# A change to a kernel

A Trainium2 kernel in raw Bass. Each change is traced through the code before it is run; then its result is given, and at the end why.

## The inputs

From the reference program:

~~~python
kernel_name = 'mk_xattn_ffn_d1_seqx_r8_f4d3d4'
~~~

The reference program's inputs, by name, type and shape:

~~~text
x: float32 [64, 64, 256]
ctx_512: float32 [64, 64, 64]
L0_xattn_Wq: float32 [2048, 256]
L0_xattn_w_kc_q: float32 [16, 128, 192]
L0_xattn_w_kc_kv: float32 [16, 128, 64]
L0_xattn_W_qr: float32 [16, 192, 64]
L0_xattn_W_kr: float32 [16, 64, 64]
L0_xattn_Wo: float32 [256, 2048]
L0_ffn_w1: float32 [1024, 256]
L0_ffn_w2: float32 [256, 1024]
~~~

## The kernel

This version passes the check below. Parts that the changes do not touch are left out, as marked.

~~~python
from contextlib import ExitStack
import numpy as np
import concourse.bass as bass
from concourse import mybir
F32 = mybir.dt.float32
F32R = mybir.dt.float32r
BF16 = mybir.dt.bfloat16
I32 = mybir.dt.int32
ALU = mybir.AluOpType
ACT = mybir.ActivationFunctionType
AX = mybir.AxisListType
P = 128
B, S, D = 64, 64, 256
L, DC = 64, 64
H, K = 16, 128
DCQ, R = 192, 64
F = 1024
HP = H // 2
KC = D // P
FC = F // P
NT = B * S // P
BB = 4
NB = B // BB
TB = BB * S
SLOTS = HP * 2
MAGIC = 1.5 * 2.0 ** 23
EPS_LN = 1e-5
EPS_Q = 1e-5
EPS_N = 1e-12
GT = 4
NG = NT // GT
GR = 4
GB = 4
QR = 8
QC = 16
NEWTON = 3
RSQRT_OPS = 3 * NEWTON + 2
PRE = RSQRT_OPS + 5
KR = 8
YR = 4
GB = 4
LAST = NT + 10
NORM_STEPS = RSQRT_OPS + 3
def build(nc, x, kv, wq, wk_t, wqr, wkr_t, wkv, wo_t, w1_t, w2_t, consts, out):
    with ExitStack() as ctx:
        place = [(nc.sbuf_base + 63) // 64 * 64]
        def sb(name, shape, dt, at=None):
            size = int(np.prod(shape[1:])) * (2 if dt == BF16 else 4)
            where = place[0] if at is None else at[0]
            assert where + size <= nc.sbuf_top, name
            t = nc.alloc_sbuf_tensor_at(name, list(shape), dt, offset=where)
            (place if at is None else at)[0] = where + (size + 63) // 64 * 64
            return t
# ... lines 54 to 64 left out
        mv = sb("mv", [P, NT, 2], F32)
        rstd = sb("rstd", [P, NT], F32)
        nmean = sb("nmean", [P, NT], F32)
        xsum = sb("xsum", [P, NT], F32)
        c1 = sb("c1", [P, NT], F32)
        nw = [sb(f"nw{i}", [P, NT], F32) for i in range(4)]
        fw = [sb(f"fw{i}", [P, 4], F32) for i in range(3)]
        gm, c2 = [sb(n, [P, NT], F32) for n in ("gm", "c2")]
        stat, amax, scl = [sb(n, [P, NB + 2, 4], F32) for n in ("stat", "amax", "scl")]
        least, wfactor = [sb(n, [P, 4], F32) for n in ("least", "wfactor")]
        level = sb("level", [P, 4], F32)
        warm = sb("warm", [P, NB], F32)
        wabs = sb("wabs", [P, 2], F32)
        wmean = sb("wmean", [P, 2], F32)
        wscale = sb("wscale", [P, 2], F32)
        base = place[0]
        at = [base]
        kvn = sb("kvn", [P, NT + 1, DC], F32, at)
        kvs = sb("kvs", [P, NT, DC], F32, at)
        kvt = sb("kvt", [P, KR, P], F32, at)
        xh = sb("xh", [P, 2, KC, TB], F32R, at)
        xl = sb("xl", [P, 2, KC, TB], F32R, at)
        xn = sb("xn", [P, 2, D], F32, at)
        shift = sb("shift", [P, 2, 512], F32R, at)
        red = sb("red", [P, 2, P], F32, at)
        free = at[0]
        at = [free]
        qf = sb("qf", [P, 2, HP, TB], F32, at)
        pe32 = sb("pe32", [P, 2, 2, 512], F32, at)
        late = at[0]
        ch = sb("ch", [P, 2, HP, P], F32R, at)
        cl = sb("cl", [P, 2, HP, P], F32R, at)
        cr = sb("cr", [P, HP, P], F32, at)
        rb = sb("rb", [P, 2, 512], F32, at)
        yc = sb("yc", [P, YR, D], F32, at)
        sqj = sb("sqj", [P, F], BF16, at)
        nmax = sb("nmax", [32, 2, 64], F32R, at)
        rs = sb("rs", [P, 2, 64], F32, at)
        ri = sb("ri", [P, 2, 64], F32, at)
        xa = sb("xa", [P, D], F32, at)
        xq = sb("xq", [P, 2, D], BF16, at)
        xqt = sb("xqt", [P, 2, KC, P], BF16, at)
        yo = sb("yo", [P, 2, D], F32, at)
        ffn = at[0]
        g = sb("g", [P, GB, F], F32, at)
        tq = sb("tq", [P, F], F32, at)
        qb = sb("qb", [P, 2, F], BF16, at)
        qt = sb("qt", [P, 2, FC, P], BF16, at)
        wo_s = sb("wo_s", [P, H, D], F32, [late])
        at = [ffn]
        wkv_s = sb("wkv_s", [P, H, DC], F32, at)
        w1_s = sb("w1_s", [P, KC, F], F32, at)
        w2_s = sb("w2_s", [P, FC, D], F32, at)
        wabs_s = sb("wabs_s", [P, F * KC], F32, at)
        at = [free]
# ... lines 120 to 130 left out
        cst = sb("cst", [P, 2 * DC + 3 * P], F32, at)
        ps = [ctx.enter_context(nc.psum_tensor(f"ps{i}", [P, 512], F32)) for i in range(4)]
        hps = [ctx.enter_context(nc.psum_tensor(f"hps{i}", [P, 1024], F32)) for i in range(2)]
        bank = [ps[0][:, :], ps[1][:, :], ps[2][:, :], ps[3][:, :],
                hps[0][:, 0:512], hps[0][:, 512:1024], hps[1][:, 0:512], hps[1][:, 512:1024]]
        QB, CB, SB, T, O = bank[0:2], bank[2:4], bank[4:6], bank[6], bank[7]
        rinv_d = nc.dram_tensor("rinv_d", [2, 2, 2, 512], F32, kind="Internal").ap()
        names = []
        names += """qr_k_loaded0 qr_k_loaded1 kr_loaded wq_loaded0 wq_loaded1 kv_loaded consts_loaded x_loaded0 x_loaded1
            x_loaded2 x_loaded3 wkv_loaded w1_loaded w2_loaded wo_loaded kv_swapped shift_rows0 shift_rows1 rinv_stored0 rinv_stored1
            rinv_spread xqt_turned0 xqt_turned1 gqt_turned0 gqt_turned1 out_stored0 out_stored1""".split()
        names += """const_set eps_set t_made t_copied d_made d_copied at_made at_act at_dve a_made a_hi a_lo_done rope_steps rope_done kvt_made
            kvt_act kvt_dve bn_stats bn_means rstd_steps""".split()
        names += """b_made b_hi_done b_lo_done w_abs_sums w_totals w_mean_steps w_rounded w_ternary""".split()
        names += """x_normed xt_made xt_hi xt_lo queries q_copied scores quad_maxima red_turned row_maxima shifted exp_done
            quad_sums rinv_steps contexts ctx_divided ctx_hi ctx_lo projected residuals x_centred x_squared x_maxima""".split()
        names += """x_scale_steps x_scaled x_rounded hidden gelu_done g_squared g_maxima
            g_scale_steps norm_steps g_scaled g_rounded products outputs kvt_turned kvt_copied""".split()
        sem = {n: ctx.enter_context(nc.semaphore(n)) for n in names}
        def at_least(e, s, value):
            if value > 0:
                e.wait_ge(s, value)
        def rsqrt(e, v, y, t, done, n):
            def step(ins):
                nonlocal n
                n = n + 1
                ins.then_inc(done, 1)
                e.wait_ge(done, n)
            step(e.tensor_scalar(t.bitcast(I32), v.bitcast(I32), 1, None, ALU.arith_shift_right))
            step(e.tensor_scalar(y.bitcast(I32), t.bitcast(I32), -1.0, float(0x5F3759DF), ALU.mult, ALU.add))
            for _ in range(NEWTON):
                step(e.scalar_tensor_tensor(out=t, in0=y, scalar=-0.5, in1=y, op0=ALU.mult, op1=ALU.mult))
                step(e.scalar_tensor_tensor(out=t, in0=t, scalar=1.0, in1=v, op0=ALU.mult, op1=ALU.mult))
                step(e.scalar_tensor_tensor(out=y, in0=t, scalar=1.5, in1=y, op0=ALU.add, op1=ALU.mult))
            return n
        XPARTS = [0, 4, 16, NT]
        XLOADS = [0, 4, 16, 24, NT]
        def statistics(dve, first, last):
            for t in range(first, last + 1):
                if t < last:
                    if t >= 4:
                        dve.wait_ge(sem["bn_means"], t - 3)
                    if t in XLOADS[:4]:
                        dve.wait_ge(sem[f"x_loaded{XLOADS.index(t)}"], 16)
                    dve.bn_stats(st6[:, t % 4, :], xs[:, t, :]).then_inc(sem["bn_stats"], 1)
                if t > first:
                    dve.wait_ge(sem["bn_stats"], t)
                    dve.bn_aggr(mv[:, t - 1, :], st6[:, (t - 1) % 4, :]).then_inc(sem["bn_means"], 1)
        def reciprocal_deviations(dve, part):
            c = slice(XPARTS[part], XPARTS[part + 1])
            n = part * (RSQRT_OPS + 2) + 1
            dve.wait_ge(sem["bn_means"], XPARTS[part + 1])
            dve.tensor_scalar(nw[0][:, c], mv[:, c, 1], EPS_LN, None, ALU.add).then_inc(sem["rstd_steps"], 1)
            dve.wait_ge(sem["rstd_steps"], n)
            rsqrt(dve, nw[0][:, c], rstd[:, c], nw[1][:, c], sem["rstd_steps"], n)
            dve.scalar_tensor_tensor(out=nmean[:, c], in0=mv[:, c, 0], scalar=-1.0, in1=rstd[:, c], op0=ALU.mult, op1=ALU.mult).then_inc(sem["rstd_steps"], 1)
# ... lines 187 to 190 left out
        def wide(t):
            return t.unsqueeze(1).to_broadcast([P, B // 2, t.shape[-1]])
        FLOOR1 = EPS_Q * EPS_N * EPS_LN ** 0.5 / D ** 0.5 * D
        FLOOR2 = EPS_Q * EPS_N / F ** 0.5
        def tile(t):
            return 0 <= t < NT
        def turns(n):
            return range(4 * ((n + 2) // 4), 4 * ((n + 2) // 4) + 4) if n % 4 == 2 and n + 2 < NT else ()
        FOLD = [CB[0], CB[1], O, O]
        USES = [("x", 0), ("q", 0, 0), ("q", 0, 1), ("x", 1), ("q", 0, 2), ("q", 0, 3)]
# ... lines 201 to 214 left out
        def hscale(a, t):
            return a[:, t // 2, t % 2:t % 2 + 1]
        def gscale(a, t):
            return a[:, t // 2 + 2, 2 + t % 2:3 + t % 2]
        def turn_bank(*use):
            return QB[USES.index(use) % 2]
        def free_bank(pe, *use):
            n = USES.index(use)
            if n >= 2:
                kind, a, *b = USES[n - 2]
                if kind == "q":
                    pe.wait_ge(sem["q_copied"], 4 * a + b[0] + 1)
                if kind == "x":
                    pe.wait_ge(sem["xt_lo"], a + 1)
                if kind == "h":
                    pe.wait_ge(sem["gelu_done"], 2 * a + b[0] + 1)
                if kind == "k":
                    pe.wait_ge(sem["kvt_copied"], a)
        DB = [bank[4], bank[5], bank[0], bank[1]]
        AT = [bank[2], bank[3], bank[6], bank[7]]
        AB = [bank[4], bank[5], bank[1], bank[2]]
        def norm_x(pool, t):
            at_least(pool, sem["xt_made"], t // 2)
            if t in XPARTS[1:3]:
                pool.wait_ge(sem["rstd_steps"], (XPARTS.index(t) + 1) * (RSQRT_OPS + 2))
            pool.tensor_scalar(xn[:, t % 2, :], xs[:, t, :], rstd[:, t:t + 1], nmean[:, t:t + 1], ALU.mult, ALU.add).then_inc(sem["x_normed"], 1)
        def x_hi(act, k):
            act.wait_ge(sem["xt_made"], k + 1)
            at_least(act, sem["queries"], 4 * (k - 1))
            act.activation(xh[:, k % 2, :, :], turn_bank("x", k).rearrange("p (c t) -> p c t", t=TB), ACT.Copy).then_inc(sem["xt_hi"], 1)
        def x_t(pe, k):
            pe.wait_ge(sem["x_normed"], 2 * k + 2)
            free_bank(pe, "x", k)
            for c in range(KC):
                for t in range(2):
                    m = pe.transpose(turn_bank("x", k)[:, c * TB + t * P:c * TB + (t + 1) * P], xn[:, t, c * P:(c + 1) * P], ident[:, :])
            m.then_inc(sem["xt_made"], 1)
        def x_lo(dve, k):
            dve.wait_ge(sem["xt_hi"], k + 1)
            dve.tensor_tensor(xl[:, k % 2, :, :].rearrange("p c t -> p (c t)"), turn_bank("x", k),
                              xh[:, k % 2, :, :].bitcast(F32).rearrange("p c t -> p (c t)"), ALU.subtract).then_inc(sem["xt_lo"], 1)
        with nc.Block() as block:
            @block.sync
            def _(sp):
                sp.dma_start(cst[:, 0:2 * DC + 2 * P], consts[:, 0:2 * DC + 2 * P]).then_inc(sem["consts_loaded"], 16)
                sp.dma_start(kv_s[:, :, :], kv).then_inc(sem["kv_loaded"], 16)
                sp.dma_start(id_c, consts[:, 2 * DC + 2 * BB * P:]).then_inc(sem["consts_loaded"], 16)
                sp.dma_start(xs[:, 0:XLOADS[1], :], x[:, 0:XLOADS[1], :]).then_inc(sem["x_loaded0"], 16)
                sp.wait_ge(sem["rope_done"], 1)
                sp.wait_ge(sem["wq_loaded1"], 16)
                sp.dma_start(kvs[0:DC, :, :], kvn[DC:P, 0:NT, :]).then_inc(sem["kv_swapped"], 16)
                sp.dma_start(kvs[DC:P, :, :], kvn[0:DC, 0:NT, :]).then_inc(sem["kv_swapped"], 16)
            @block.gpsimd
            def _(pool):
                pool.memset(ones[:, :], 1.0).then_inc(sem["const_set"], 1)
                for k, w in ((0, D), (1, F)):
                    pool.memset(least[:, 2 * k:2 * k + 2], EPS_N ** 2 * (EPS_LN * D ** 2 if k == 0 else 1.0) / w).then_inc(sem["eps_set"], 1)
                pool.memset(level[:, 0:2], -1.0 / 127.0).then_inc(sem["eps_set"], 1)
                pool.memset(level[:, 2:4], 1.0 / 127.0).then_inc(sem["eps_set"], 1)
                pool.memset(shift[:, :, :].bitcast(F32), 0.0).then_inc(sem["const_set"], 1)
                pool.memset(red[:, :, :], 1.0).then_inc(sem["const_set"], 2)
                pool.wait_ge(sem["rstd_steps"], RSQRT_OPS + 2)
                for t in range(2):
                    norm_x(pool, t)
            @block.scalar
            def _(act):
                for hh in range(2):
                    hs = slice(hh * H // 2, (hh + 1) * H // 2)
                    done = sem[f"qr_k_loaded{hh}"]
                    act.dma_start(wqr_a[:, hs, :], wqr[0:P, hs, :]).then_inc(done, 16)
                    act.dma_start(wk_a[:, hs, :], wk_t[0:P, hs, :]).then_inc(done, 16)
                    act.dma_start(wqr_b[:, hs, :], wqr[P:DCQ, hs, :]).then_inc(done, 16)
                    act.dma_start(wk_b[:, hs, :], wk_t[P:DCQ, hs, :]).then_inc(done, 16)
                for e in range(2):
                    act.dma_start(wkr_s[R * e:R * e + R, :, :], wkr_t.rearrange("r (j e) d -> r j e d", e=2)[:, :, e, :]).then_inc(sem["kr_loaded"], 16)
                for hh in range(2):
                    hs = slice(hh * H // 2, (hh + 1) * H // 2)
                    act.dma_start(wq_s[:, hs, :], wq[:, hs, :]).then_inc(sem[f"wq_loaded{hh}"], 16)
                act.dma_start(xs[:, XLOADS[1]:XLOADS[2], :], x[:, XLOADS[1]:XLOADS[2], :]).then_inc(sem["x_loaded1"], 16)
                for q in range(4):
                    act.wait_ge(sem["t_made"], q + 1)
                    for e in range(2):
                        half = slice(R * e, R * e + R)
                        act.activation(t_s[half, 2 * q:2 * q + 2, :], bank[q][half, :].rearrange("p (j e k) -> p j e k", e=2, k=K)[:, :, e, :],
                                       ACT.Copy).then_inc(sem["t_copied"], 1)
# ... lines 300 to 315 left out
            def _(pe):
                for j in range(HP):
                    if j % 4 == 0:
                        pe.wait_ge(sem[f"qr_k_loaded{j // 4}"], 64)
                    o = bank[j // 2][:, (j % 2) * 2 * K:(j % 2 + 1) * 2 * K]
                    pair = slice(2 * j, 2 * j + 2)
                    pe.matmul(o, wqr_a[:, pair, :].rearrange("p e r -> p (e r)"), wk_a[:, pair, :].rearrange("p e k -> p (e k)"), start=True, stop=False)
                    m = pe.matmul(o, wqr_b[:, pair, :].rearrange("p e r -> p (e r)"), wk_b[:, pair, :].rearrange("p e k -> p (e k)"), start=False, stop=True)
                    if j % 2:
                        m.then_inc(sem["t_made"], 1)
                pe.wait_ge(sem["kr_loaded"], 32)
                for q in range(2):
                    pe.wait_ge(sem["t_copied"], 4 * q + 4)
                    for j in range(4):
                        for e in range(2):
                            half = slice(R * e, R * e + R)
                            m = pe.matmul(DB[2 * q + e][:, j * DC:(j + 1) * DC], t_s[half, 4 * q + j, :], wkr_s[half, 4 * q + j, :],
                                          start=True, stop=True, skip_group_check=True)
                            if j == 3:
                                m.then_inc(sem["d_made"], 1)
# ... lines 336 to 343 left out
                for j in range(HP):
# ... lines 345 to 351 left out
                    for e in range(2):
                        m = pe.matmul(AT[j // 2][DC * e:DC * e + DC, (j % 2) * D:(j % 2 + 1) * D], d_s[:, e, j, :], wq_s[:, 2 * j + e, :],
                                      start=True, stop=True, skip_group_check=True)
                    if j % 2:
                        m.then_inc(sem["at_made"], 1)
# ... lines 357 to 366 left out
            def _(dve):
                def a_lo(q):
                    dve.wait_ge(sem["a_hi"], q + 1)
                    o = slice((q // 2) * 512, (q // 2 + 1) * 512)
                    dve.tensor_tensor(al[:, q % 2, o], AB[q], ah[:, q % 2, o].bitcast(F32), ALU.subtract).then_inc(sem["a_lo_done"], 1)
                dve.wait_ge(sem["consts_loaded"], 32)
# ... lines 373 to 378 left out
                dve.wait_ge(sem["rope_steps"], 3)
                dve.tensor_tensor(kvn[:, 0:NT, :], kvn[:, 0:NT, :], rot[:, :, :], ALU.add).then_inc(sem["rope_done"], 1)
                dve.wait_ge(sem["rope_done"], 1)
                dve.tensor_copy(kvn[:, NT, :], kvn[:, 0, :]).then_inc(sem["rope_done"], 1)
# ... lines 383 to 387 left out
                    dve.wait_ge(sem["at_made"], q + 1)
                    dve.tensor_copy(at_s[:, 2 * q:2 * q + 2, :], AT[q].rearrange("p (j d) -> p j d", d=D)).then_inc(sem["at_dve"], 1)
                for q in range(4):
                    a_lo(q)
                    if q == 1:
                        x_lo(dve, 0)
        with nc.Block() as block:
            @block.sync
            def _(sp):
                def shift_rows(u):
                    p = u % 2
                    sp.wait_ge(sem["row_maxima"], u + 1)
                    at_least(sp, sem["shifted"], 2 * (u - 1))
                    for gg in range(2):
                        sp.dma_start(shift[BB * gg:BB * gg + 2, p, :].bitcast(F32).rearrange("b (k s) -> b k s", s=32),
                                     nmax[:, p, 32 * gg:32 * gg + 32].bitcast(F32)).then_inc(sem[f"shift_rows{p}"], 16)
                def rinv_rows(u):
                    p = u % 2
                    sp.wait_ge(sem["rinv_steps"], 2 * u + 2)
                    at_least(sp, sem["rinv_spread"], 32 * (u - 1))
                    for b in range(2):
                        sp.dma_start(rinv_d[p, b, :, :].rearrange("g (k s) -> k g s", s=32),
                                     ri[64 + 16 * b:64 + 16 * b + 16, p, :].rearrange("k (g s) -> k g s", s=32)).then_inc(sem[f"rinv_stored{p}"], 16)
                def rinv_spread(u):
                    p = u % 2
                    sp.wait_ge(sem[f"rinv_stored{p}"], 32 * (u // 2 + 1))
                    at_least(sp, sem["ctx_divided"], 2 * u)
                    for half in range(2):
                        rows = rinv_d[p, :, :, :].rearrange("b g n -> (b g) n")[half:4 - half:3 - 2 * half, :]
                        sp.dma_start(rb[64 * half:64 * half + 64, :, :], rows.partition_broadcast(64)).then_inc(sem["rinv_spread"], 16)
                def turn_x(t):
                    sp.wait_ge(sem["x_rounded"], t + 1)
                    at_least(sp, sem["hidden"], 2 * (t - 1))
                    sp.dma_start_transpose(xqt[:, t % 2, :, :], xq[:, t % 2, :]).then_inc(sem[f"xqt_turned{t % 2}"], 16)
                def turn_g(t):
                    sp.wait_ge(sem["g_rounded"], t + 1)
                    at_least(sp, sem["products"], t - 1)
                    sp.dma_start_transpose(qt[:, t % 2, :, :], qb[:, t % 2, :]).then_inc(sem[f"gqt_turned{t % 2}"], 16)
                def store(t):
                    sp.wait_ge(sem["outputs"], t + 1)
                    sp.dma_start(out[:, t, :], yo[:, t % 2, :]).then_inc(sem[f"out_stored{t % 2}"], 16)
                sp.dma_start(wkv_s[:, :, :], wkv).then_inc(sem["wkv_loaded"], 16)
                sp.dma_start(wo_s[:, :, :], wo_t).then_inc(sem["wo_loaded"], 16)
                for n in range(LAST + 1):
# ... lines 432 to 436 left out
                    if tile(n):
                        shift_rows(n)
                    if n == 0:
                        sp.dma_start(w1_s[:, :, :], w1_t.rearrange("(a p) n -> p a n", p=P)).then_inc(sem["w1_loaded"], 16)
# ... lines 441 to 445 left out
                        turn_g(n - 9)
                    if tile(n - 1):
                        rinv_rows(n - 1)
                        rinv_spread(n - 1)
                    if tile(n - 11):
                        store(n - 11)
                sp.wait_ge(sem["out_stored0"], 16 * (NT // 2))
                sp.wait_ge(sem["out_stored1"], 16 * (NT // 2))
            @block.gpsimd
            def _(pool):
                def ctx_lo(u, b):
                    pool.wait_ge(sem["ctx_hi"], 2 * u + b + 1)
                    at_least(pool, sem["projected"], u - 1)
                    pool.tensor_tensor(cl[:, u % 2, :, b * S:(b + 1) * S], cr[:, :, b * S:(b + 1) * S],
                                       ch[:, u % 2, :, b * S:(b + 1) * S].bitcast(F32), ALU.subtract).then_inc(sem["ctx_lo"], 1)
                def centre(t):
                    pool.wait_ge(sem["residuals"], t + 1)
                    at_least(pool, sem["x_squared"], t - YR + 1)
                    at_least(pool, sem["x_maxima"], t - YR + 1)
                    at_least(pool, sem["x_scaled"], t - YR + 1)
                    pool.tensor_scalar(yc[:, t % YR, :], xs[:, t, :], -float(D), xsum[:, t:t + 1], ALU.mult, ALU.add).then_inc(sem["x_centred"], 1)
                def x_round(t):
                    pool.wait_ge(sem["x_scale_steps"], 2 * (t // 2 + 1))
                    at_least(pool, sem["x_rounded"], t)
                    pool.tensor_scalar(xa[:, :], yc[:, t % YR, :], c1[:, t:t + 1], MAGIC, ALU.mult, ALU.add).then_inc(sem["x_scaled"], 1)
                    pool.wait_ge(sem["x_scaled"], t + 1)
                    at_least(pool, sem[f"xqt_turned{t % 2}"], 16 * (t // 2))
                    pool.tensor_scalar(xq[:, t % 2, :], xa[:, :], 1.0, -MAGIC, ALU.mult, ALU.add).then_inc(sem["x_rounded"], 1)
                def g_round(t):
                    pool.wait_ge(sem["g_scale_steps"], 2 * (t // 2 + 1))
                    at_least(pool, sem["g_rounded"], t)
                    pool.tensor_scalar(tq[:, :], g[:, t % GB, :], c2[:, t:t + 1], MAGIC, ALU.mult, ALU.add).then_inc(sem["g_scaled"], 1)
                    pool.wait_ge(sem["g_scaled"], t + 1)
                    at_least(pool, sem[f"gqt_turned{t % 2}"], 16 * (t // 2))
                    pool.tensor_scalar(qb[:, t % 2, :], tq[:, :], 1.0, -MAGIC, ALU.mult, ALU.add).then_inc(sem["g_rounded"], 1)
                def ternary(k):
                    pool.wait_ge(sem["w_rounded"], 2 * k + 2)
                    w, q = ((w1_s, w1q), (w2_s, w2q))[k]
                    pool.tensor_scalar(q[:, :, :], w[:, :, :], 1.0, -MAGIC, ALU.mult, ALU.add).then_inc(sem["w_ternary"], 1)
                for t in range(2, 4):
                    norm_x(pool, t)
                for n in range(LAST):
                    if n % 2 == 0 and tile(n - 6):
                        x_round(n - 6)
                        x_round(n - 5)
                    if n % 2 and tile(n - 9):
                        g_round(n - 9)
                    if tile(n - 2):
                        ctx_lo(n - 2, 0)
                        ctx_lo(n - 2, 1)
                    if tile(n - 3):
                        centre(n - 3)
                    if n % 2 == 0 and tile(n + 4):
                        norm_x(pool, n + 4)
                        norm_x(pool, n + 5)
                    if n % 2 == 0 and tile(n - 9):
                        g_round(n - 9)
                    if n in (5, 7):
                        ternary(n // 2 - 2)
            @block.scalar
            def _(act):
                def q_out(k, b):
                    act.wait_ge(sem["queries"], 4 * k + b + 1)
                    at_least(act, sem["scores"], 2 * (k - 1))
                    act.activation(qf[:, k % 2, 2 * b:2 * b + 2, :], turn_bank("q", k, b).rearrange("p (h t) -> p h t", t=TB), ACT.Copy).then_inc(sem["q_copied"], 1)
                def kvt_out(m):
                    act.wait_ge(sem["kvt_turned"], m)
                    at_least(act, sem["scores"], 4 * m - 3)
                    act.activation(kvt[:, 4 * m % KR:4 * m % KR + 4, :], turn_bank("k", m).rearrange("p (i c) -> p i c", c=P), ACT.Copy).then_inc(sem["kvt_copied"], 1)
                def exp(u, b):
                    act.wait_ge(sem["shifted"], 2 * u + b + 1)
                    at_least(act, sem["contexts"], u - 1)
                    at_least(act, sem["quad_sums"], 2 * u + b - 3)
                    act.activation(pe32[:, u % 2, b, :], SB[b], ACT.Exp).then_inc(sem["exp_done"], 1)
                def ctx_hi(u, b):
                    act.wait_ge(sem["ctx_divided"], 2 * u + b + 1)
                    at_least(act, sem["projected"], u - 1)
                    act.activation(ch[:, u % 2, :, b * S:(b + 1) * S], cr[:, :, b * S:(b + 1) * S], ACT.Copy).then_inc(sem["ctx_hi"], 1)
                def square_x(t):
                    act.wait_ge(sem["x_centred"], t + 1)
                    at_least(act, sem["x_squared"], t)
                    at_least(act, sem["g_squared"], t - 4)
                    act.activation(sqj[:, 0:D], yc[:, t % YR, :], ACT.Square, scale=float(D) ** -0.5, accum_out=hscale(stat, t)).then_inc(sem["x_squared"], 1)
                def gelu(t, half):
                    act.wait_ge(sem["hidden"], 2 * t + half + 1)
                    if half == 0:
                        act.wait_ge(sem["norm_steps"], NORM_STEPS * (t // 2 + 1))
                        at_least(act, sem["g_scaled"], t - GB + 1)
                        at_least(act, sem["g_maxima"], t - GB + 1)
                        at_least(act, sem["g_squared"], t - GB + 1)
                    act.activation(g[:, t % GB, 512 * half:512 * half + 512], turn_bank("h", t, half), ACT.Gelu, scale=hscale(scl, t)).then_inc(sem["gelu_done"], 1)
                def square_g(t):
                    act.wait_ge(sem["gelu_done"], 2 * t + 2)
                    at_least(act, sem["g_squared"], t)
                    act.wait_ge(sem["x_squared"], min(t + 5, NT))
                    act.activation(sqj[:, :], g[:, t % GB, :], ACT.Square, scale=float(F) ** -0.5, accum_out=gscale(stat, t)).then_inc(sem["g_squared"], 1)
                def w_sum(k):
                    w, s = ((w1_s, "w1_loaded"), (w2_s, "w2_loaded"))[k]
                    act.wait_ge(sem[s], 16)
                    at_least(act, sem["w_abs_sums"], k)
                    act.activation(wabs_s[:, :], w[:, :, :].rearrange("p a n -> p (a n)"), ACT.Abs,
                                   accum_out=wabs[:, k:k + 1]).then_inc(sem["w_abs_sums"], 1)
                def b_hi(q):
                    act.wait_ge(sem["b_made"], q + 1)
                    act.activation(bh[:, 2 * q:2 * q + 2, :], FOLD[q].rearrange("p (h d) -> p h d", d=D), ACT.Copy).then_inc(sem["b_hi_done"], 1)
# ... lines 551 to 554 left out
                for n in range(LAST):
# ... lines 556 to 569 left out
                    if tile(n - 2):
                        ctx_hi(n - 2, 0)
                        ctx_hi(n - 2, 1)
                    if k < NB:
                        q_out(k, b + 1)
# ... lines 575 to 589 left out
            def _(pe):
                def kv_t(m):
                    free_bank(pe, "k", m)
                    for i in range(4):
                        ins = pe.transpose(turn_bank("k", m)[:, i * P:(i + 1) * P], kvn[:, 4 * m + i:4 * m + i + 2, :].rearrange("p j d -> p (j d)"), ident[:, :])
                    ins.then_inc(sem["kvt_turned"], 1)
                def queries(k, b):
                    if b == 0:
                        pe.wait_ge(sem["xt_lo"], k + 1)
                    free_bank(pe, "q", k, b)
                    for j in range(2):
                        o = turn_bank("q", k, b)[:, j * TB:(j + 1) * TB]
                        cols = slice((2 * b + j) * P, (2 * b + j + 1) * P)
                        for c in range(KC):
                            pe.matmul(o, ah[:, c, cols], xh[:, k % 2, c, :], start=(c == 0), stop=False)
                            pe.matmul(o, ah[:, c, cols], xl[:, k % 2, c, :], start=False, stop=False)
                            m = pe.matmul(o, al[:, c, cols], xh[:, k % 2, c, :], start=False, stop=(c == KC - 1))
                    m.then_inc(sem["queries"], 1)
                def scores(u):
# ... lines 609 to 611 left out
                    if u >= 3:
                        at_least(pe, sem["kvt_copied"], u // 4)
                    at_least(pe, sem["exp_done"], 2 * u)
                    for b in range(2):
                        cols = slice((u % 2) * P + b * S, (u % 2) * P + (b + 1) * S)
                        for gg in range(2):
                            src, dst = slice(64 * gg, 64 * gg + 64), slice(64 * (gg ^ b), 64 * (gg ^ b) + 64)
                            m = pe.matmul(SB[b][dst, :], kvt[src, (u - gg) % KR, b * L:(b + 1) * L], qf[src, k % 2, :, cols], start=True, stop=False, skip_group_check=True)
                    m.then_inc(sem["scores"], 1)
                def turned(u):
                    if u < NT:
                        pe.wait_ge(sem["quad_maxima"], 2 * u + 2)
                    if u >= 1:
                        pe.wait_ge(sem["quad_sums"], 2 * u)
                    at_least(pe, sem["row_maxima"], u)
                    at_least(pe, sem["rinv_steps"], 2 * (u - 2) + 1)
                    if u == 3:
                        pe.wait_ge(sem["w_abs_sums"], 2)
                        pe.matmul(T[:, 2 * P:2 * P + 2], ones[:, :], wabs[:, :], start=True, stop=True).then_inc(sem["w_totals"], 1)
                    if u == 4:
                        pe.wait_ge(sem["w_mean_steps"], 3)
                    pe.transpose(T[:, 0:P], red[:, u % 2, :], ident[:, :]).then_inc(sem["red_turned"], 1)
                def shifts(u):
                    pe.wait_ge(sem[f"shift_rows{u % 2}"], 32 * (u // 2 + 1))
                    for b in range(2):
                        pe.matmul(SB[b], em[:, b, :], shift[:, u % 2, :], start=False, stop=True, skip_group_check=True).then_inc(sem["shifted"], 1)
                def contexts(u):
                    pe.wait_ge(sem["exp_done"], 2 * u + 2)
                    at_least(pe, sem["ctx_divided"], 2 * u)
                    for b in range(2):
                        for gg in range(2):
                            src, dst = slice(64 * (gg ^ b), 64 * (gg ^ b) + 64), slice(64 * gg, 64 * gg + 64)
                            m = pe.matmul(CB[b][dst, :], (kvn, kvs)[gg][src, u, :], pe32[src, u % 2, b, :], start=True, stop=True, skip_group_check=True)
                    m.then_inc(sem["contexts"], 1)
                def project(u, half):
                    if half == 0:
                        pe.wait_ge(sem["ctx_lo"], 2 * u + 2)
                        at_least(pe, sem["outputs"], u - 7)
                        at_least(pe, sem["residuals"], u)
                    for hp in range(half * HP // 2, (half + 1) * HP // 2):
                        c_h, c_l = ch[:, u % 2, hp, :], cl[:, u % 2, hp, :]
                        pe.matmul(O[:, 0:D], c_h, bh[:, hp, :], start=(hp == 0), stop=False)
                        pe.matmul(O[:, 0:D], c_h, bl[:, hp, :], start=False, stop=False)
                        m = pe.matmul(O[:, 0:D], c_l, bh[:, hp, :], start=False, stop=(hp == HP - 1))
                    if half == 1:
                        m.then_inc(sem["projected"], 1)
                def fold_out(q):
                    if q == 3:
                        pe.wait_ge(sem["b_lo_done"], 3)
                    for j in range(2):
                        for gg in range(2):
                            h = 2 * (2 * q + j) + gg
                            m = pe.matmul(FOLD[q][gg * DC:(gg + 1) * DC, j * D:(j + 1) * D], wkv_s[:, h, :], wo_s[:, h, :], start=True, stop=True,
                                          skip_group_check=True)
                    m.then_inc(sem["b_made"], 1)
                def up(t, half):
                    pe.wait_ge(sem[f"xqt_turned{t % 2}"], 16 * (t // 2 + 1))
                    if t == 0 and half == 0:
                        pe.wait_ge(sem["w_ternary"], 1)
                    free_bank(pe, "h", t, half)
                    for c in range(KC):
                        m = pe.matmul(turn_bank("h", t, half), xqt[:, t % 2, c, :], w1q[:, c, 512 * half:512 * half + 512], start=(c == 0), stop=(c == KC - 1))
                    m.then_inc(sem["hidden"], 1)
                def down(t):
                    pe.wait_ge(sem[f"gqt_turned{t % 2}"], 16 * (t // 2 + 1))
                    pe.wait_ge(sem["residuals"], min(t + 8, NT))
                    if t == 0:
                        pe.wait_ge(sem["w_ternary"], 2)
                    at_least(pe, sem["outputs"], t)
                    for c in range(FC):
                        m = pe.matmul(O[:, D:2 * D], qt[:, t % 2, c, :], w2q[:, c, :], start=(c == 0), stop=(c == FC - 1))
                    m.then_inc(sem["products"], 1)
# ... lines 684 to 687 left out
                for n in range(LAST):
# ... lines 689 to 721 left out
                    if tile(n - 1):
                        if n == 1:
                            pe.wait_ge(sem["b_lo_done"], 2)
                            pe.wait_ge(sem["kv_swapped"], 32)
                        contexts(n - 1)
                    if tile(n - 10):
                        down(n - 10)
                    if n % 2 and tile(n - 7):
                        up(n - 7, 1)
            @block.vector
            def _(dve):
                def quadrant_max(u, b):
                    if b == 0:
                        dve.wait_ge(sem["scores"], u + 1)
                        if u == 0:
                            dve.wait_ge(sem["const_set"], 6)
                    dve.tensor_reduce(red[:, u % 2, 16 * b:16 * b + 16], SB[b].rearrange("p (k s) -> p k s", s=32), AX.X, ALU.max,
                                      apply_transpose=True).then_inc(sem["quad_maxima"], 1)
                def quadrant_sum(u, b):
                    dve.wait_ge(sem["exp_done"], 2 * u + b + 1)
                    if b == 0:
                        at_least(dve, sem["red_turned"], u)
                    dve.tensor_reduce(red[:, (u + 1) % 2, 64 + 16 * b:80 + 16 * b], pe32[:, u % 2, b, :].rearrange("p (k s) -> p k s", s=32),
                                      AX.X, ALU.add, apply_transpose=True).then_inc(sem["quad_sums"], 1)
                def row_max(u):
                    dve.wait_ge(sem["red_turned"], u + 1)
                    at_least(dve, sem[f"shift_rows{u % 2}"], 32 * (u // 2))
                    dve.tensor_reduce(nmax[:, u % 2, :].rearrange("p (g s) -> p g s", s=32),
                                      T[0:32, 0:P].rearrange("p (g a s) -> p g s a", g=2, a=2), AX.X, ALU.max, negate=True).then_inc(sem["row_maxima"], 1)
                def row_sum(u):
                    hi = slice(64, 96)
                    dve.wait_ge(sem["red_turned"], u + 2)
                    dve.tensor_reduce(rs[hi, u % 2, :].rearrange("p (g s) -> p g s", s=32),
                                      T[hi, 0:P].rearrange("p (g a s) -> p g s a", g=2, a=2), AX.X, ALU.add).then_inc(sem["rinv_steps"], 1)
                    dve.wait_ge(sem["rinv_steps"], 2 * u + 1)
                    at_least(dve, sem[f"rinv_stored{u % 2}"], 32 * (u // 2))
                    dve.reciprocal(ri[hi, u % 2, :], rs[hi, u % 2, :]).then_inc(sem["rinv_steps"], 1)
                def divide(u, b):
                    if b == 0:
                        dve.wait_ge(sem["contexts"], u + 1)
                        dve.wait_ge(sem["rinv_spread"], 32 * (u + 1))
                        at_least(dve, sem["ctx_lo"], 2 * u)
                    dve.tensor_tensor(cr[:, :, b * S:(b + 1) * S], CB[b].rearrange("p (h s) -> p h s", s=S),
                                      rb[:, b, :].rearrange("p (h s) -> p h s", s=S), ALU.mult).then_inc(sem["ctx_divided"], 1)
                def residual(t):
                    dve.wait_ge(sem["projected"], t + 1)
                    dve.scalar_tensor_tensor(out=xs[:, t, :], in0=O[:, 0:D], scalar=1.0, in1=xs[:, t, :], op0=ALU.mult, op1=ALU.add,
                                             accum_out=xsum[:, t:t + 1]).then_inc(sem["residuals"], 1)
                def x_max(t):
                    dve.wait_ge(sem["x_centred"], t + 1)
                    dve.tensor_reduce(hscale(amax, t), yc[:, t % YR, :], AX.X, ALU.max, apply_absolute_value=True).then_inc(sem["x_maxima"], 1)
                def x_scale(p):
                    c = slice(2 * p, 2 * p + 2)
                    dve.wait_ge(sem["x_maxima"], 2 * p + 2)
                    dve.scalar_tensor_tensor(out=gm[:, c], in0=amax[:, p, 0:2], scalar=FLOOR1, in1=level[:, 0:2], op0=ALU.max, op1=ALU.mult).then_inc(sem["x_scale_steps"], 1)
                    dve.wait_ge(sem["x_scale_steps"], 2 * p + 1)
                    dve.reciprocal(c1[:, c], gm[:, c]).then_inc(sem["x_scale_steps"], 1)
                def g_max(t):
                    dve.wait_ge(sem["gelu_done"], 2 * t + 2)
                    dve.tensor_reduce(gscale(amax, t), g[:, t % GB, :], AX.X, ALU.max, apply_absolute_value=True).then_inc(sem["g_maxima"], 1)
                def g_scale(p):
                    c = slice(2 * p, 2 * p + 2)
                    dve.wait_ge(sem["g_maxima"], 2 * p + 2)
                    dve.scalar_tensor_tensor(out=gm[:, c], in0=amax[:, p + 2, 2:4], scalar=FLOOR2, in1=level[:, 2:4], op0=ALU.max, op1=ALU.mult).then_inc(sem["g_scale_steps"], 1)
                    dve.wait_ge(sem["g_scale_steps"], 2 * p + 1)
                    dve.reciprocal(c2[:, c], gm[:, c]).then_inc(sem["g_scale_steps"], 1)
                def norms(j):
                    c = slice(2 if j >= NB else 0, 2 if j < 2 else 4)
                    v, r, t, m, s = fw[0][:, c], fw[1][:, c], fw[2][:, c], amax[:, j, c], scl[:, j, c]
                    done, n = sem["norm_steps"], NORM_STEPS * j
                    if j < NB:
                        dve.wait_ge(sem["x_squared"], 2 * j + 2)
                        dve.wait_ge(sem["x_maxima"], 2 * j + 2)
                    if j >= 2:
                        dve.wait_ge(sem["g_squared"], 2 * j - 2)
                        dve.wait_ge(sem["g_maxima"], 2 * j - 2)
                    at_least(dve, done, n)
                    dve.scalar_tensor_tensor(out=v, in0=stat[:, j, c], scalar=1.0, in1=least[:, c], op0=ALU.mult, op1=ALU.max).then_inc(done, 1)
                    dve.wait_ge(done, n + 1)
                    rsqrt(dve, v, r, t, done, n + 1)
                    dve.scalar_tensor_tensor(out=t, in0=r, scalar=1.0, in1=m, op0=ALU.mult, op1=ALU.mult).then_inc(done, 1)
                    dve.wait_ge(done, n + NORM_STEPS - 1)
                    dve.scalar_tensor_tensor(out=s, in0=t, scalar=EPS_Q, in1=wfactor[:, c], op0=ALU.max, op1=ALU.mult).then_inc(done, 1)
                def finish(t):
                    dve.wait_ge(sem["products"], t + 1)
                    dve.wait_ge(sem["norm_steps"], NORM_STEPS * (t // 2 + 3))
                    at_least(dve, sem[f"out_stored{t % 2}"], 16 * (t // 2))
                    dve.scalar_tensor_tensor(out=yo[:, t % 2, :], in0=O[:, D:2 * D], scalar=gscale(scl, t),
                                             in1=xs[:, t, :], op0=ALU.mult, op1=ALU.add).then_inc(sem["outputs"], 1)
                def w_means():
                    dve.wait_ge(sem["w_totals"], 1)
                    total = T[:, 2 * P:2 * P + 2]
                    dve.tensor_scalar(wmean[:, 0:2], total, 1.0 / (F * D), EPS_Q, ALU.mult, ALU.max).then_inc(sem["w_mean_steps"], 1)
                    for k in range(2):
                        dve.tensor_scalar(wfactor[:, 2 * k:2 * k + 2], total[:, k:k + 1].to_broadcast([P, 2]), 1.0 / (F * D * 127.0), EPS_Q / 127.0,
                                          ALU.mult, ALU.max).then_inc(sem["w_mean_steps"], 1)
                    dve.wait_ge(sem["w_mean_steps"], 1)
                    dve.reciprocal(wscale[:, :], wmean[:, 0:2]).then_inc(sem["w_mean_steps"], 1)
                    dve.wait_ge(sem["w_mean_steps"], 4)
                def ternary(n):
                    k, w = n // 2, (w1_s, w2_s)[n // 2]
                    if n % 2 == 0:
                        dve.tensor_scalar(w[:, :, :], w[:, :, :], wscale[:, k:k + 1], 1.0, ALU.mult, ALU.min).then_inc(sem["w_rounded"], 1)
                    else:
                        dve.wait_ge(sem["w_rounded"], n)
                        dve.tensor_scalar(w[:, :, :], w[:, :, :], -1.0, MAGIC, ALU.max, ALU.add).then_inc(sem["w_rounded"], 1)
                def b_lo(q):
                    dve.wait_ge(sem["b_hi_done"], q + 1)
                    dve.tensor_tensor(bl[:, 2 * q:2 * q + 2, :].rearrange("p h d -> p (h d)"), FOLD[q],
                                      bh[:, 2 * q:2 * q + 2, :].bitcast(F32).rearrange("p h d -> p (h d)"), ALU.subtract).then_inc(sem["b_lo_done"], 1)
# ... lines 832 to 880 left out
def _constants():
# ... lines 882 to 886 left out
    c[:, 0:DC], c[:, DC:2 * DC] = np.tile(cos, (2, 1)), np.tile(sin, (2, 1))
    for b in range(BB):
        for gg in range(2):
            at = 2 * DC + b * P + gg * 64
            c[BB * gg + b, at:at + 64] = 1
# ... lines 892 to 896 left out
def kernel(x, ctx_512, L0_xattn_Wq, L0_xattn_w_kc_q, L0_xattn_w_kc_kv, L0_xattn_W_qr, L0_xattn_W_kr, L0_xattn_Wo, L0_ffn_w1, L0_ffn_w2):
    import concourse.bacc as _bacc
    from concourse.bass_utils import run_bass_kernel_spmd as _run
    def lay(a, shape, axes):
        return np.ascontiguousarray(np.asarray(a).reshape(shape).transpose(axes))
# ... lines 902 to 915 left out
    aps = {n: nc.dram_tensor(n, a.shape, mybir.dt.from_np(a.dtype), kind="ExternalInput").ap() for n, a in ins.items()}
    aps["out"] = nc.dram_tensor("out", (P, NT, D), F32, kind="ExternalOutput").ap()
# ... lines 918 to 922 left out
~~~

## The check

Each version is built for the chip and then run in the instruction-level simulator with its race detector on. The run must end, and the outputs must be finite and agree with the reference within bounds. A version can fail by a data race, a semaphore race, a deadlock, NaN or inf, wrong values, a read of memory that it has not written, or a refusal by the build. The simulator fills memory that was never written with NaN and refuses most reads of bytes that still belong to an earlier tile. The race detector takes semaphore waits and drains, with what follows from them, as order. Queue order serves between TensorE's matmuls and transposes, except in the row-tile case below; on another engine it does not order a compute instruction's write after an earlier compute instruction's read, whatever the distance. It also counts as data races, when nothing orders them, two engines on one PSUM bank and 32-partition quadrant, reads included; two matmuls from different row tiles of one tiling mode into one bank and quadrant; and two Pool instructions in which different Q7 cores both read or both write the same 16 partitions, the cores being counted from each operand's start partition. A wait on an engine's compute instruction covers its earlier compute instructions. Most reads of SBUF or PSUM bytes last written under another tensor's name are refused, padding included.

## Change 1, to the kernel above

~~~diff
--- before.py
+++ after.py
@@ -77,6 +77,7 @@
         wabs = sb("wabs", [P, 2], F32)
         wmean = sb("wmean", [P, 2], F32)
         wscale = sb("wscale", [P, 2], F32)
+        minus = sb("minus", [P, 64], F32)
         base = place[0]
         at = [base]
         kvn = sb("kvn", [P, NT + 1, DC], F32, at)
@@ -98,7 +99,7 @@
         rb = sb("rb", [P, 2, 512], F32, at)
         yc = sb("yc", [P, YR, D], F32, at)
         sqj = sb("sqj", [P, F], BF16, at)
-        nmax = sb("nmax", [32, 2, 64], F32R, at)
+        nmax = sb("nmax", [P, 2, 64], F32R, at)
         rs = sb("rs", [P, 2, 64], F32, at)
         ri = sb("ri", [P, 2, 64], F32, at)
         xa = sb("xa", [P, D], F32, at)
@@ -143,7 +144,7 @@
             kvt_act kvt_dve bn_stats bn_means rstd_steps""".split()
         names += """b_made b_hi_done b_lo_done w_abs_sums w_totals w_mean_steps w_rounded w_ternary""".split()
         names += """x_normed xt_made xt_hi xt_lo queries q_copied scores quad_maxima red_turned row_maxima shifted exp_done
-            quad_sums rinv_steps contexts ctx_divided ctx_hi ctx_lo projected residuals x_centred x_squared x_maxima""".split()
+            quad_sums row_sums row_inverses contexts ctx_divided ctx_hi ctx_lo projected residuals x_centred x_squared x_maxima""".split()
         names += """x_scale_steps x_scaled x_rounded hidden gelu_done g_squared g_maxima
             g_scale_steps norm_steps g_scaled g_rounded products outputs kvt_turned kvt_copied""".split()
         sem = {n: ctx.enter_context(nc.semaphore(n)) for n in names}
@@ -271,6 +272,7 @@
                     pool.memset(least[:, 2 * k:2 * k + 2], EPS_N ** 2 * (EPS_LN * D ** 2 if k == 0 else 1.0) / w).then_inc(sem["eps_set"], 1)
                 pool.memset(level[:, 0:2], -1.0 / 127.0).then_inc(sem["eps_set"], 1)
                 pool.memset(level[:, 2:4], 1.0 / 127.0).then_inc(sem["eps_set"], 1)
+                pool.memset(minus[:, :], -1.0).then_inc(sem["eps_set"], 1)
                 pool.memset(shift[:, :, :].bitcast(F32), 0.0).then_inc(sem["const_set"], 1)
                 pool.memset(red[:, :, :], 1.0).then_inc(sem["const_set"], 2)
                 pool.wait_ge(sem["rstd_steps"], RSQRT_OPS + 2)
@@ -400,14 +402,14 @@
                     at_least(sp, sem["shifted"], 2 * (u - 1))
                     for gg in range(2):
                         sp.dma_start(shift[BB * gg:BB * gg + 2, p, :].bitcast(F32).rearrange("b (k s) -> b k s", s=32),
-                                     nmax[:, p, 32 * gg:32 * gg + 32].bitcast(F32)).then_inc(sem[f"shift_rows{p}"], 16)
+                                     nmax[64:96, p, 32 * gg:32 * gg + 32].bitcast(F32)).then_inc(sem[f"shift_rows{p}"], 16)
                 def rinv_rows(u):
                     p = u % 2
-                    sp.wait_ge(sem["rinv_steps"], 2 * u + 2)
+                    sp.wait_ge(sem["row_inverses"], u + 1)
                     at_least(sp, sem["rinv_spread"], 32 * (u - 1))
                     for b in range(2):
                         sp.dma_start(rinv_d[p, b, :, :].rearrange("g (k s) -> k g s", s=32),
-                                     ri[64 + 16 * b:64 + 16 * b + 16, p, :].rearrange("k (g s) -> k g s", s=32)).then_inc(sem[f"rinv_stored{p}"], 16)
+                                     ri[16 * b:16 * b + 16, p, :].rearrange("k (g s) -> k g s", s=32)).then_inc(sem[f"rinv_stored{p}"], 16)
                 def rinv_spread(u):
                     p = u % 2
                     sp.wait_ge(sem[f"rinv_stored{p}"], 32 * (u // 2 + 1))
@@ -458,6 +460,11 @@
                     at_least(pool, sem["projected"], u - 1)
                     pool.tensor_tensor(cl[:, u % 2, :, b * S:(b + 1) * S], cr[:, :, b * S:(b + 1) * S],
                                        ch[:, u % 2, :, b * S:(b + 1) * S].bitcast(F32), ALU.subtract).then_inc(sem["ctx_lo"], 1)
+                def row_inverse(u):
+                    hi = slice(0, 32)
+                    pool.wait_ge(sem["row_sums"], u + 1)
+                    at_least(pool, sem[f"rinv_stored{u % 2}"], 32 * (u // 2))
+                    pool.tensor_tensor(ri[hi, u % 2, :], rs[hi, u % 2, :], minus[hi, :], ALU.pow).then_inc(sem["row_inverses"], 1)
                 def centre(t):
                     pool.wait_ge(sem["residuals"], t + 1)
                     at_least(pool, sem["x_squared"], t - YR + 1)
@@ -490,6 +497,8 @@
                         x_round(n - 5)
                     if n % 2 and tile(n - 9):
                         g_round(n - 9)
+                    if tile(n - 1):
+                        row_inverse(n - 1)
                     if tile(n - 2):
                         ctx_lo(n - 2, 0)
                         ctx_lo(n - 2, 1)
@@ -624,7 +633,7 @@
                     if u >= 1:
                         pe.wait_ge(sem["quad_sums"], 2 * u)
                     at_least(pe, sem["row_maxima"], u)
-                    at_least(pe, sem["rinv_steps"], 2 * (u - 2) + 1)
+                    at_least(pe, sem["row_sums"], u - 1)
                     if u == 3:
                         pe.wait_ge(sem["w_abs_sums"], 2)
                         pe.matmul(T[:, 2 * P:2 * P + 2], ones[:, :], wabs[:, :], start=True, stop=True).then_inc(sem["w_totals"], 1)
@@ -735,27 +744,25 @@
                         dve.wait_ge(sem["scores"], u + 1)
                         if u == 0:
                             dve.wait_ge(sem["const_set"], 6)
-                    dve.tensor_reduce(red[:, u % 2, 16 * b:16 * b + 16], SB[b].rearrange("p (k s) -> p k s", s=32), AX.X, ALU.max,
+                    dve.tensor_reduce(red[:, u % 2, 64 + 16 * b:80 + 16 * b], SB[b].rearrange("p (k s) -> p k s", s=32), AX.X, ALU.max,
                                       apply_transpose=True).then_inc(sem["quad_maxima"], 1)
                 def quadrant_sum(u, b):
                     dve.wait_ge(sem["exp_done"], 2 * u + b + 1)
                     if b == 0:
                         at_least(dve, sem["red_turned"], u)
-                    dve.tensor_reduce(red[:, (u + 1) % 2, 64 + 16 * b:80 + 16 * b], pe32[:, u % 2, b, :].rearrange("p (k s) -> p k s", s=32),
+                    dve.tensor_reduce(red[:, (u + 1) % 2, 16 * b:16 * b + 16], pe32[:, u % 2, b, :].rearrange("p (k s) -> p k s", s=32),
                                       AX.X, ALU.add, apply_transpose=True).then_inc(sem["quad_sums"], 1)
                 def row_max(u):
                     dve.wait_ge(sem["red_turned"], u + 1)
                     at_least(dve, sem[f"shift_rows{u % 2}"], 32 * (u // 2))
-                    dve.tensor_reduce(nmax[:, u % 2, :].rearrange("p (g s) -> p g s", s=32),
-                                      T[0:32, 0:P].rearrange("p (g a s) -> p g s a", g=2, a=2), AX.X, ALU.max, negate=True).then_inc(sem["row_maxima"], 1)
+                    dve.tensor_reduce(nmax[64:96, u % 2, :].rearrange("p (g s) -> p g s", s=32),
+                                      T[64:96, 0:P].rearrange("p (g a s) -> p g s a", g=2, a=2), AX.X, ALU.max, negate=True).then_inc(sem["row_maxima"], 1)
                 def row_sum(u):
-                    hi = slice(64, 96)
+                    hi = slice(0, 32)
                     dve.wait_ge(sem["red_turned"], u + 2)
+                    at_least(dve, sem["row_inverses"], u - 1)
                     dve.tensor_reduce(rs[hi, u % 2, :].rearrange("p (g s) -> p g s", s=32),
-                                      T[hi, 0:P].rearrange("p (g a s) -> p g s a", g=2, a=2), AX.X, ALU.add).then_inc(sem["rinv_steps"], 1)
-                    dve.wait_ge(sem["rinv_steps"], 2 * u + 1)
-                    at_least(dve, sem[f"rinv_stored{u % 2}"], 32 * (u // 2))
-                    dve.reciprocal(ri[hi, u % 2, :], rs[hi, u % 2, :]).then_inc(sem["rinv_steps"], 1)
+                                      T[hi, 0:P].rearrange("p (g a s) -> p g s a", g=2, a=2), AX.X, ALU.add).then_inc(sem["row_sums"], 1)
                 def divide(u, b):
                     if b == 0:
                         dve.wait_ge(sem["contexts"], u + 1)
~~~

### Trace

1. The hunks, in order.
 - A new `minus` `[P, 64]` F32 (256 bytes per partition) sits before `base`.
 - `nmax` goes from 32 to P partitions.
 - `rinv_steps` is replaced by `row_sums` and `row_inverses`.
 - Pool gains a memset of `minus` that increments `eps_set`.
 - `shift_rows` reads `nmax[64:96]`. `rinv_rows` waits on `row_inverses` and reads `ri[16*b:16*b+16]`.
 - Pool gains `row_inverse(u)`, a two-tensor `ALU.pow`, called for n-1 before `ctx_lo(n-2, …)`.
 - `turned` waits on `row_sums`.
 - On VectorE the maxima move to `red` columns 64..95 and the sums to 0..31. `row_max` uses partitions 64:96, and `row_sum` uses 0:32, loses its reciprocal and gains a wait on `row_inverses`.

2. Space. `sb` computes size from `shape[1:]`, so `nmax` keeps its 512 bytes. Growth is 256 bytes, and the total cannot be formed because allocations are left out. `wo_s` starts at `late` and takes 16·256·4 = 16384 bytes, while `ch` and `cl` take 8192 each. `wo_s` therefore ends before `cr` and never covers `nmax`; relative offsets stay put.

3. Do the swapped rows agree end to end? `T[:, 0:P]` is the transpose of `red[:, u % 2, :]`, so column j becomes row j.
 - Maxima: b=0 in columns 64..79, b=1 in 80..95, hence T rows 64..95. `row_max` reads `T[64:96]` and writes `nmax[64:96]`. The DMA takes 32 rows of 32 elements into two `shift` rows of 16 by 32, with row order 16b+k as before.
 - Sums: columns 16b..16b+15, rows 0..31, `rs[0:32]`, `ri[0:32]`, and the stores take 0..15 and 16..31.
 - The column sets are disjoint and slots are still `u % 2` and `(u + 1) % 2`. No half-swapped index remains.

4. Is anything read before it is written? `red` is memset whole to 1.0, so `turned(0)` reads ones in columns 0..31. `row_sum(0)` waits for `red_turned` 2, and `turned(1)` waits for `quad_sums` 2, so it sees both sums of u=0. `nmax`, `rs` and `ri` are read only on the partitions written under those names.

5. `minus`: Pool writes it and later reads it. The Trainium skill's GPSIMD page warns that consecutive Pool instructions are no barrier between cores, so is there a semaphore chain? The memset precedes that of `red`, whose increment goes to `const_set`. `quadrant_max(0, 0)` has `dve.wait_ge(sem["const_set"], 6)`. `const_set` gets 4 from printed Pool lines, and the other increments are left out. If all 6 are needed, VectorE has passed the `red` memset, which covers the earlier `minus` memset. VectorE then increments `row_sums`, and `row_inverse(0)` waits for it. Core k also handles the same partitions in both instructions, since both start at 0.

6. `eps_set` now ends at 5 rather than 4. No printed line waits on it. The new increment is the fifth on one engine, so a threshold of 4 or less is still met by the earlier memsets. It cannot stand in for one of them.

7. `rs` hazards. u=0: the wait is `at_least(…, -1)`, none. u=2: `row_inverses` ≥ 1, so `row_inverse(0)` has read slot 0. u=17: ≥ 16, so `row_inverse(15)` has read slot 1. u=31: ≥ 30, covering `row_inverse(29)`. The read-after-write is `pool.wait_ge(sem["row_sums"], u + 1)`. Both directions are closed.

8. `ri` hazards. `row_inverse(2)` waits for `rinv_stored0` ≥ 32, both stores of u=0. u=31 waits for `rinv_stored1` ≥ 480, which is 15 odd tiles of 32. SP reads after `row_inverses` ≥ u+1. Stores of u+2 cannot be issued before `row_inverse(u+2)`, which itself waits for the full count, so no partial DMA count can meet a wait.

9. T's reuse. The old bound 2(u-2)+1 meant the `row_sum(u-2)` reduction was complete; `row_sums` ≥ u-1 means the same. At u=3: `row_sums` ≥ 2, `row_maxima` ≥ 3. PE writes bank 6 only after VectorE's reads of `turned(2)`. No new bank conflict.

10. Did the removed same-engine wait on `rinv_steps` order anything else on VectorE? `gm[:, c]` is shared by `x_scale` and `g_scale`. The second follows via `x_scale_steps`, `x_round`, `hidden`, `gelu_done` and `g_maxima`, so it does not lean on the removed wait. `finish` reads `xs` after `products`, and `down` waits on `residuals`. `cr` is held by `ctx_lo`. None of these needed it.

11. Could Pool's new blocking point make a cycle? In trip n, `row_inverse(n-1)` needs `row_sum(n-1)`, hence `turned(n)`. Behind it wait `ctx_lo(n-2)`, `centre(n-3)` and `norm_x(n+4)`.
 - `divide(n-1)` needs `ctx_lo(n-2)`, but it also needs `rinv_spread` of n-1, so `row_sum(n-1)` must come before it on VectorE anyway.
 - `project(u, 0)` needs `outputs` ≥ u-7; with `down(n-10)` near the end of PE's trip, that points to project(n-3) in trip n. It needs `ctx_lo(n-3)`, from Pool's trip n-1, behind `turned(n-1)` only.
 - `x_round` and `g_round` ahead of it already preceded `ctx_lo(n-2)`, so what they need already had to come before `divide(n-1)`.
 - `row_sum(n-1)` waits for `row_inverse(n-3)`, two trips back.
 - `x_t` for tiles n+4 and n+5 placed before `turned(n)`, or `x_max(n-3)` before `row_sum(n-1)`, would close a cycle. The PE and VectorE trip orders are left out. Old Pool already put those norms behind `centre(n-3)`, hence behind a whole project(n-3), so `x_t` on them comes after project(n-3) on PE. No printed line shows a cycle.

12. First and last trips: n=0 has no `row_inverse`; n=1 does u=0; n=32 does u=31, which needs `red_turned` 33. `turned` has `if u < NT` for u=32, and `row_sum` needed that count before. Counts match at 32.

13. Operand legality. `row_inverse` has three SBUF `[32, 64]` F32 operands starting at partition 0; no PSUM, so the GPSIMD prohibition is respected. The start at 0 keeps cores 0 and 1 on their own partitions. Whether Pool's tensor-tensor form takes `pow` the Trainium skill does not say; the enum member is used with ordinary fp32 operands. Numerically, each sum of exponentials is positive, and power -1 is its reciprocal to fp32-like accuracy.

14. `row_max` reads PSUM and writes SBUF in quadrant 2, `row_sum` in quadrant 0. Each has one tensor input, so the two-SBUF-input hang does not apply.

15. Weighing. Data placement, counts and hazards all close. The remaining risks are `pow` on Pool and a cycle through the unseen trip order. The riskiest new access is Pool's read of `rs` against VectorE's rewrite, closed by `at_least(dve, sem["row_inverses"], u - 1)`. The forecast is a pass.

Verdict before the run: it passes the check (chance of passing: 80 in 100).

### Result

The version passed the check. It also gave the right result on a Trainium2 chip.

## Why change 1 passed

A near version failed with a data race:

~~~text
RaceCondition: Serialization hazard (Pool instruction with Q7 core 0 reading SBUF partitions 64-79 then Pool instruction with Q7 core 4 reading SBUF partitions 64-79): the earlier instruction is Pool instruction #21 and engine Pool is only synchronized with Pool instructions through #20 when the current instruction issues; two Q7 cores both reading, or both writing, the same 16 SBUF partitions at the same time can corrupt data and hang the Pool engine (seen on trn2 hardware). Make the Pool engine wait for the earlier instruction's completion before it issues the current one.
Earlier instruction:
[cut]
~~~

From that version to this one (the hunks that bear on the fault; 4 others are left out):

~~~diff
--- before.py
+++ after.py
@@ -462,5 +462,5 @@
                                        ch[:, u % 2, :, b * S:(b + 1) * S].bitcast(F32), ALU.subtract).then_inc(sem["ctx_lo"], 1)
                 def row_inverse(u):
-                    hi = slice(64, 96)
+                    hi = slice(0, 32)
                     pool.wait_ge(sem["row_sums"], u + 1)
                     at_least(pool, sem[f"rinv_stored{u % 2}"], 32 * (u // 2))
@@ -751,13 +751,13 @@
                     if b == 0:
                         at_least(dve, sem["red_turned"], u)
-                    dve.tensor_reduce(red[:, (u + 1) % 2, 64 + 16 * b:80 + 16 * b], pe32[:, u % 2, b, :].rearrange("p (k s) -> p k s", s=32),
+                    dve.tensor_reduce(red[:, (u + 1) % 2, 16 * b:16 * b + 16], pe32[:, u % 2, b, :].rearrange("p (k s) -> p k s", s=32),
                                       AX.X, ALU.add, apply_transpose=True).then_inc(sem["quad_sums"], 1)
                 def row_max(u):
                     dve.wait_ge(sem["red_turned"], u + 1)
                     at_least(dve, sem[f"shift_rows{u % 2}"], 32 * (u // 2))
-                    dve.tensor_reduce(nmax[:, u % 2, :].rearrange("p (g s) -> p g s", s=32),
-                                      T[0:32, 0:P].rearrange("p (g a s) -> p g s a", g=2, a=2), AX.X, ALU.max, negate=True).then_inc(sem["row_maxima"], 1)
+                    dve.tensor_reduce(nmax[64:96, u % 2, :].rearrange("p (g s) -> p g s", s=32),
+                                      T[64:96, 0:P].rearrange("p (g a s) -> p g s a", g=2, a=2), AX.X, ALU.max, negate=True).then_inc(sem["row_maxima"], 1)
                 def row_sum(u):
-                    hi = slice(64, 96)
+                    hi = slice(0, 32)
                     dve.wait_ge(sem["red_turned"], u + 2)
                     at_least(dve, sem["row_inverses"], u - 1)
~~~

The place most easily broken is Pool's new `row_inverse`, a 32-partition `pool.tensor_tensor` among Pool instructions that span all 128 partitions. `hi = slice(0, 32)` keeps it right: counted from start 0, cores 0 and 1 take partitions 0-15 and 16-31, the same cores that take them in `ctx_lo`, `centre` and `norm_x`.

The near version had `hi = slice(64, 96)`. There core 0 takes 64-79, while core 4 takes them in a full-width instruction. The message reports exactly that pair of cores, both reading, with Pool synchronized only through #20 when #21 was the earlier instruction. Of the printed Pool code only `row_inverse` starts at 64 there, so #21 is one of its calls. Likely the pair is `row_inverse(n - 1)` followed by `ctx_lo(n - 2, 0)`; the cut message names neither. `ctx_lo(n - 2, 0)` waits on `ctx_hi`, which through `divide` and `rinv_spread` covers `row_inverse(n - 2)`, one call too early.

The deciding rule is stated under "The check": cores are counted from each operand's start partition, and two Pool instructions in which different cores both read or both write the same 16 partitions need an order. The message reports a breach of it. The GPSIMD page adds that consecutive Pool instructions are no barrier between cores. `row_sum` moved to `T[0:32]` so that `rs` lies where `row_inverse` now reads.

The trace in hindsight. The forecast was right. Step 13 decided it: "The start at 0 keeps cores 0 and 1 on their own partitions." Step 5 says the same of `minus`. Step 15 nevertheless names the `rs` rewrite as the riskiest access, while the near run shows it was the core mapping.



Step 5's `const_set` total and step 11's trip order rested on left-out lines, and step 13's accuracy of `pow` was a guess. The pass settles for this version that no cycle arises, that Pool accepts `ALU.pow` here and that the values stay within bounds; the chip run also gave the right result.

To carry over. When a partition-sliced compute instruction is moved to Pool, count its Q7 cores from each operand's start partition and compare them with the neighbouring Pool instructions. A different core on the same 16 partitions, both instructions reading or both writing them, needs an explicit drain or a wait that covers that very instruction, not the previous trip's.
